# A change to a kernel

A Trainium2 kernel in Tile for eight cores. Each change is traced through the code before it is run; then its result is given, and at the end why.

## The inputs

From the reference program:

~~~python
kernel_name = 'mk_rec_standalone_d1_rec_r8_8d88cc'
_drawn_inputs = setup_float32
def setup_float32(seed: int=0):
    np.random.seed(seed)
    _w = jnp.asarray
    def _rec_inputs():
        import jax
        import jax.numpy as jnp
        _rk = jax.random.key(0)
        r_x = -0.000125008 + 0.999885 * jax.random.normal(jax.random.fold_in(_rk, 1), (2048, 32, 64), jnp.float32)
        return r_x
    r_x = _rec_inputs()
    def _L0_rec_setup():
        import jax, jax.numpy as jnp
        import numpy as np
        B, N_FEAT, D = (2048, 32, 64)
        HID1, HID2, HOF = (1024, 512, 64)
        OUT = 1
        N_PAIRS = N_FEAT * (N_FEAT - 1) // 2
        EPS = 1e-05
        def _batchnorm(h, g, beta):
            m = jnp.mean(h, axis=0)
            v = jnp.var(h, axis=0)
            return g * (h - m) * jax.lax.rsqrt(v + EPS) + beta
        _IU, _JU = np.triu_indices(N_FEAT, k=1)
        key = jax.random.key(0)
        ks = jax.random.split(key, 16)
        s = 0.02
        return {'x': jax.random.normal(ks[0], (B, N_FEAT, D), dtype=jnp.float32), 'W1': jax.random.normal(ks[1], (N_FEAT * D, HID1), dtype=jnp.float32) * s, 'b1': jnp.zeros((HID1,), jnp.float32), 'g1': jnp.ones((HID1,), jnp.float32), 'beta1': jnp.zeros((HID1,), jnp.float32), 'W2': jax.random.normal(ks[2], (HID1, HID2), dtype=jnp.float32) * s, 'b2': jnp.zeros((HID2,), jnp.float32), 'g2': jnp.ones((HID2,), jnp.float32), 'beta2': jnp.zeros((HID2,), jnp.float32), 'W3': jax.random.normal(ks[3], (HID2, HOF), dtype=jnp.float32) * s, 'b3': jnp.zeros((HOF,), jnp.float32), 'Wc': jax.random.normal(ks[4], (HOF + N_PAIRS, OUT), dtype=jnp.float32) * s, 'bc': jnp.zeros((OUT,), jnp.float32)}
    _L0_rec_all = _L0_rec_setup()
    _L0_rec_in = {k: v for k, v in _L0_rec_all.items() if k in ('W1', 'b1', 'g1', 'beta1', 'W2', 'b2', 'g2', 'beta2', 'W3', 'b3', 'Wc', 'bc')}
    del _L0_rec_all
    return {'r_x': r_x, 'L0_rec_W1': _L0_rec_in['W1'], 'L0_rec_b1': _L0_rec_in['b1'], 'L0_rec_g1': _L0_rec_in['g1'], 'L0_rec_beta1': _L0_rec_in['beta1'], 'L0_rec_W2': _L0_rec_in['W2'], 'L0_rec_b2': _L0_rec_in['b2'], 'L0_rec_g2': _L0_rec_in['g2'], 'L0_rec_beta2': _L0_rec_in['beta2'], 'L0_rec_W3': _L0_rec_in['W3'], 'L0_rec_b3': _L0_rec_in['b3'], 'L0_rec_Wc': _L0_rec_in['Wc'], 'L0_rec_bc': _L0_rec_in['bc']}
def setup_float32(seed=0):
    import zlib
    import numpy as np
    out = dict(_drawn_inputs(seed))
    spreads = {'L0_rec_b1': (0.0, 2.0),
     'L0_rec_g1': (1.0, 0.6),
     'L0_rec_beta1': (0.0, 2.0),
     'L0_rec_b2': (0.0, 2.0),
     'L0_rec_g2': (1.0, 0.6),
     'L0_rec_beta2': (0.0, 0.8),
     'L0_rec_b3': (0.0, 2.0)}
    factors = {'L0_rec_W1': 2.777, 'L0_rec_W2': 2.77, 'L0_rec_W3': 2.716}
    for name, (base, spread) in spreads.items():
        noise = np.random.default_rng([zlib.crc32(name.encode()), seed]).standard_normal(out[name].shape)
        drawn = base * np.exp(spread * noise) if base else spread * noise
        out[name] = jnp.asarray(drawn.astype(out[name].dtype))
    for name, factor in factors.items():
        out[name] = (out[name] * factor).astype(out[name].dtype)
    return out
def setup_inputs():
    return {k: jnp.asarray(v).astype(jnp.bfloat16) for k, v in setup_float32(0).items()}
~~~

## The kernel

This version passes the check below.

~~~python
import numpy as np
import concourse.bass as bass
from concourse import mybir
F32 = mybir.dt.float32
BF = mybir.dt.bfloat16
ACTF = mybir.ActivationFunctionType
ALU = mybir.AluOpType
AX = mybir.AxisListType
B, NF, D = 2048, 32, 64
H1, H2, HOF = 1024, 512, 64
EPS = 1e-5
def input_shard_spec():
    return {"r_x": (("core_a", "core_b", "hbm"), None, None)}
def _constants():
    iu, ju = np.triu_indices(NF, k=1)
    a = np.zeros((128, 4, 32), np.float32)
    b = np.zeros((128, 4, 32), np.float32)
    for p in range(496):
        a[p // 4, p % 4, iu[p]] = 1.0
        b[p // 4, p % 4, ju[p]] = 1.0
    r = np.arange(128)
    mask = (r[:, None] % 4 == r[None, :] % 4).astype(np.float32)
    expand = np.zeros((128, 128), np.float32)
    expand[r // 4, r] = 1.0
    return np.concatenate([a.reshape(128, 128), b.reshape(128, 128), mask, expand], axis=1)
def kernel(tc, ins, outs):
    nc = tc.nc
    import ml_dtypes
    x = ins["r_x"].rearrange("b n d -> b (n d)")
    W1, W2, W3, Wc = (ins["L0_rec_" + n] for n in ("W1", "W2", "W3", "Wc"))
    const = nc.inline_tensor(_constants().astype(ml_dtypes.bfloat16), name="pair_consts")
    ident = nc.inline_tensor(np.eye(36).astype(ml_dtypes.bfloat16), name="ident36")
    with tc.sbuf_pool(name="sb", bufs=1) as sb, tc.psum_pool(name="ps", bufs=1) as ps:
        def T(shape, dt, name, **kw):
            return sb.tile(shape, dt, name=name, **kw)
        def P(shape, tag, bufs, dt=F32):
            return ps.tile(shape, dt, name=tag, tag=tag, bufs=bufs)
        xr = [T([128, 8, 256], BF, "xr0"), T([128, 8, 256], BF, "xr1")]
        xall = T([128, 8, 512], BF, "xall")
        xt = [T([128, 256, 2], BF, f"xt{t}") for t in range(8)]
        xp = [T([128, 256, 2], BF, f"xp{t}") for t in range(8)]
        pr = [T([128, 256, 2], BF, f"pr{t}") for t in range(8)]
        w1 = [T([128, 2, H1], BF, f"w1_{t}") for t in range(8)]
        w2 = [T([128, 2, H2], BF, f"w2_{i}") for i in range(4)]
        w3 = T([128, 4, HOF], BF, "w3")
        wcb = T([128, HOF], BF, "wcb")
        wp = T([124, 4], BF, "wp")
        b3r = T([1, HOF], BF, "b3r")
        bcr = T([1, 1], BF, "bcr")
        cst = T([128, 512], BF, "cst")
        idt = T([36, 36], BF, "idt")
        prow = T([36, 128], BF, "prow")
        par = T([128, 36], F32, "par")
        zero = T([128, 512], BF, "zero")
        h = [T([128, 256], BF, f"h{i}") for i in range(8)]
        hn = [T([128, 256], BF, f"hn{i}") for i in range(8)]
        h2 = [T([128, 256], BF, f"h2_{i}") for i in range(3)]
        h2h = [T([128, 128], BF, f"h2_3{i}") for i in range(2)]
        h2s = [T([128, 128], BF, f"h2s{i}") for i in range(2)]
        sizes = [4, 4, 2, 1, 2]
        st = [T([128, n, 6], F32, f"st{k}") for k, n in enumerate(sizes)]
        rv = [T([128, 8, n * 6], F32, f"rv{k}") for k, n in enumerate(sizes)]
        row = T([128, 64], BF, "row")
        rowA = T([32, 64], BF, "rowA")
        ones = T([128, 128], F32, "ones")
        onesb = T([128, 32], BF, "onesb")
        epsT = T([128, 1], F32, "epsT")
        with tc.manual_schedule(), tc.collective(
            replica_groups=[list(range(8))],
            shared_outs=[r[:] for r in rv] + [rowA[:]], sems=6,
        ) as cc:
            sy, ac, po = nc.sync, nc.scalar, nc.gpsimd
            def load_x(c):
                for q in range(4):
                    sy.dma_start(out=xr[c][32 * q:32 * q + 32, :, :],
                                 in_=x[:, 512 * q + 256 * c:512 * q + 256 * c + 256].rearrange("(g p) k -> p g k", p=32))
            W1v = W1.rearrange("(q t j e) h -> t q j e h", q=4, t=8, j=32, e=2)
            def load_w1(t, e, lo=0, hi=H1):
                sy.dma_start(out=w1[t][:, e, lo:hi], in_=W1v[t, :, :, e, lo:hi])
            load_x(0)
            load_w1(0, 0, 0, 512)
            load_w1(0, 0, 512, H1)
            load_w1(0, 1)
            for t in range(1, 4):
                load_w1(t, 0)
                load_w1(t, 1)
            load_x(1)
            for lo in (0, 512):
                for t in range(4, 8):
                    for e in range(2):
                        load_w1(t, e, lo, lo + 512)
                if lo == 0:
                    sy.dma_start(out=cst[:], in_=const[:, :])
            po.dma_start(out=idt[:], in_=ident[:, :])
            nc.scalar.preload_act_table(ACTF.Sqrt)
            r0 = 0
            for nme, n in (("b1", 8), ("g1", 8), ("beta1", 8), ("b2", 4), ("g2", 4), ("beta2", 4)):
                po.dma_start(out=prow[r0:r0 + n, :], in_=ins["L0_rec_" + nme][:].rearrange("(r c) -> r c", c=128))
                r0 += n
            po.dma_start(out=wp[:], in_=Wc[HOF:HOF + 496, 0].rearrange("(p c) -> p c", c=4))
            def load_w2(i):
                sy.dma_start(out=w2[i][:], in_=W2[256 * i:256 * i + 256, :].rearrange("(c p) n -> p c n", p=128))
            def load_output_weights():
                sy.dma_start(out=wcb[:], in_=Wc[0:HOF, 0].unsqueeze(0).to_broadcast([128, HOF]))
                sy.dma_start(out=w3[:], in_=W3.rearrange("(u p) j -> p u j", p=128))
                sy.dma_start(out=b3r[:], in_=ins["L0_rec_b3"][:].unsqueeze(0))
                sy.dma_start(out=bcr[:], in_=ins["L0_rec_bc"][:].unsqueeze(0))
            nc.vector.memset(zero[:], 0.0)
            warm = P([128, 512], "z", 3)
            for i in range(8):
                nc.tensor.matmul(warm[:], lhsT=zero[:, 0:128], rhs=zero[:], start=True, stop=True)
            nc.vector.memset(ones[:], 1.0)
            nc.vector.memset(onesb[:], 1.0)
            nc.vector.memset(epsT[:], EPS)
            def xpose(t):
                out = xt[t][:].rearrange("p b e -> p (b e)").bitcast(F32).rearrange("p (g b) -> p g b", g=8)
                nc.vector.transpose(out=out, in_=xr[t // 4][:].bitcast(F32)[:, :, 32 * (t % 4):32 * (t % 4) + 32])
            def xpose_pairs(t):
                src = xall[:].bitcast(F32).rearrange("p g (n d) -> p g n d", n=8)[:, :, :, 4 * t:4 * t + 4]
                nc.vector.transpose(out=xp[t][:].rearrange("p b e -> p (b e)").bitcast(F32), in_=src)
            accA = [P([128, 2, 256], "acc", 4) for i in range(4)]
            def mmA(t, e, i):
                nc.tensor.matmul(accA[i % 4][:, i // 4, :], lhsT=w1[t][:, e, 128 * i:128 * i + 128],
                                 rhs=xt[t][:, :, e], start=(t == 0 and e == 0 and i < 4),
                                 stop=(t == 7 and e == 1), skip_group_check=True)
            def stepA(t, e):
                for i in range(8):
                    mmA(t, e, i)
            def flat(v):
                return v[:].rearrange("p b e -> p (b e)")
            zt, zs = {}, {}
            def pairs_mm(t):
                zt[t] = P([128, 512], "z", 3)
                nc.tensor.matmul(zt[t][:], lhsT=g[:], rhs=flat(xp[t]), start=True, stop=True)
            def pairs_copy(t):
                zs[t] = T([128, 512], BF, f"zs{t}")
                nc.scalar.copy(zs[t][:], zt[t][:])
            def pairs_mul(t, eng):
                eng.tensor_tensor(out=flat(pr[t]), in0=(zs if t in zs else zt)[t][:], in1=flat(xp[t]), op=ALU.mult)
            for t in range(4):
                xpose(t)
            for t in range(4, 8):
                xpose(t)
            for c in range(2):
                nc.scalar.copy(xall[:, 0:4, 256 * c:256 * c + 256], xr[c][:, 0:4, :])
                nc.gpsimd.tensor_copy(xall[:, 4:8, 256 * c:256 * c + 256], xr[c][:, 4:8, :])
            wb0 = T([124, 4, 32], BF, "wb0")
            u32 = T([32, 32], BF, "u32")
            g = T([128, 128], BF, "g")
            w3m = T([128, 4, HOF], F32, "w3m")
            w3c = T([128, 4], F32, "w3c")
            gw = T([128, 4], F32, "gw")
            q4 = T([128, 4], F32, "q4")
            qs = T([128, 1], F32, "qs")
            bj = T([1, HOF], F32, "bj")
            s0 = T([1, 1], F32, "s0")
            c0 = T([128, 1], F32, "c0")
            def output_weights(step):
                if step == 0:
                    nc.gpsimd.tensor_tensor(out=w3m[:], in0=w3[:], in1=wcb[:].unsqueeze(1).to_broadcast([128, 4, HOF]), op=ALU.mult)
                elif step == 1:
                    nc.vector.tensor_reduce(out=w3c[:], in_=w3m[:], axis=AX.X, op=ALU.add)
                elif step == 2:
                    nc.vector.scalar_tensor_tensor(out=bj[:], in0=b3r[:], scalar=1.0, in1=wcb[0:1, :], op0=ALU.mult, op1=ALU.mult, accum_out=s0[:])
                elif step == 3:
                    nc.vector.tensor_tensor(out=gw[:], in0=par[:, 28:32], in1=w3c[:], op=ALU.mult)
                    nc.vector.scalar_tensor_tensor(out=q4[:], in0=par[:, 32:36], scalar=1.0, in1=w3c[:], op0=ALU.mult, op1=ALU.mult, accum_out=qs[:])
                    nc.vector.tensor_tensor(out=s0[:], in0=s0[:], in1=bcr[:], op=ALU.add)
                else:
                    nc.vector.tensor_tensor(out=qs[0:1, :], in0=qs[0:1, :], in1=s0[:], op=ALU.add)
            def stepA(ts, tiles):
                for t in ts:
                    for i in tiles:
                        for e in range(2):
                            mmA(t, e, i)
            for t in range(4):
                for e in range(2):
                    for i in range(8):
                        mmA(t, e, i)
            pT = P([128, 36], "fin", 1, BF)
            nc.tensor.transpose(pT[:], prow[:], idt[:])
            nc.vector.tensor_copy(par[:], pT[:])
            for t in (4, 5):
                for e in range(2):
                    for i in range(4):
                        mmA(t, e, i)
            for t in range(5):
                xpose_pairs(t)
            stepA((6,), range(2))
            nc.vector.tensor_tensor(out=wb0[:], in0=cst[0:124, 128:256].rearrange("p (c n) -> p c n", c=4),
                                    in1=wp[:].unsqueeze(2).to_broadcast([124, 4, 32]), op=ALU.mult)
            def relu_stats(psum_ap, bias, dst, stat):
                nc.scalar.activation(dst, psum_ap, ACTF.Relu, bias=bias)
                nc.vector.bn_stats(out=stat, in_=dst)
            def send(k):
                inc = cc.remote_dma_broadcast_einops(rv[k][:], st[k][:].rearrange("p i s -> p (i s)"), remote_sem=cc.sems[k],
                                                     repeat="R p f -> S p R f")
                cc.wait_inc(cc.sems[k], inc, acquire=[rv[k][:]])
            mv, sd, rs, sl, nm, sh = ([T([128, n, 2] if m == "mv" else [128, n], F32, f"{m}{g}") for g, n in ((0, 4), (1, 4))]
                              for m in ("mv", "sd", "rs", "sl", "nm", "sh"))
            hg = {i: T([128, 256], BF, f"hg{i}") for i in (0, 4)}
            def at(i):
                return i // 4, i % 4
            def aggr(i):
                g, j = at(i)
                nc.vector.bn_aggr(out=mv[g][:, j, :], in_=rv[g][:, :, 6 * j:6 * j + 6])
            def negmean(g):
                nc.vector.tensor_scalar(out=nm[g][:], in0=mv[g][:, :, 0], scalar1=-1.0, scalar2=None, op0=ALU.mult)
            def root(g):
                nc.scalar.activation(sd[g][:], mv[g][:, :, 1], ACTF.Sqrt, bias=epsT[:], scale=1.0)
            def recip(g):
                nc.vector.reciprocal(out=rs[g][:], in_=sd[g][:])
            def slope(g):
                nc.vector.tensor_tensor(out=sl[g][:], in0=rs[g][:], in1=par[:, 8 + 4 * g:12 + 4 * g], op=ALU.mult)
            def shift(g, step):
                if step == 0:
                    nc.vector.tensor_tensor(out=sh[g][:], in0=sl[g][:], in1=nm[g][:], op=ALU.mult)
                else:
                    nc.vector.tensor_tensor(out=sh[g][:], in0=sh[g][:], in1=par[:, 16 + 4 * g:20 + 4 * g], op=ALU.add)
            def centre(i):
                g, j = at(i)
                nc.vector.tensor_scalar(out=hg[i][:], in0=h[i][:], scalar1=mv[g][:, j, 0:1], scalar2=par[:, 8 + i:9 + i],
                                        op0=ALU.subtract, op1=ALU.mult)
            def scale(i):
                g, j = at(i)
                nc.vector.tensor_scalar(out=hn[i][:], in0=hg[i][:], scalar1=rs[g][:, j:j + 1], scalar2=par[:, 16 + i:17 + i],
                                        op0=ALU.mult, op1=ALU.add)
            def norm(i, eng):
                g, j = at(i)
                a, c = sl[g][:, j:j + 1], sh[g][:, j:j + 1]
                if eng is nc.scalar:
                    eng.activation(hn[i][:], h[i][:], ACTF.Identity, bias=c, scale=a)
                else:
                    eng.tensor_scalar(out=hn[i][:], in0=h[i][:], scalar1=a, scalar2=c, op0=ALU.mult, op1=ALU.add)
            def relu1(i):
                nc.scalar.activation(h[i][:], accA[i % 4][:, i // 4, :], ACTF.Relu, bias=par[:, i:i + 1])
            def stats1(i):
                nc.vector.bn_stats(out=st[i // 4][:, i % 4, :], in_=h[i][:])
            stepA((6,), range(2, 4))
            stepA((7,), (0,))
            up = P([32, 32], "z", 3)
            for c in range(4):
                nc.tensor.matmul(up[:], lhsT=cst[0:124, 32 * c:32 * c + 32], rhs=wb0[:, c, :], start=(c == 0), stop=(c == 3))
            nc.vector.tensor_copy(u32[:], up[:])
            stepA((7,), (1, 2))
            gp = P([128, 128], "z", 3)
            nc.tensor.matmul(gp[:], lhsT=cst[0:32, 384:512], rhs=u32[:].unsqueeze(2).to_broadcast([32, 32, 4]), start=True, stop=True)
            nc.vector.tensor_tensor(out=g[:], in0=gp[:], in1=cst[:, 256:384], op=ALU.mult)
            stepA((7,), (3,))
            for t in range(5, 8):
                xpose_pairs(t)
            for i in range(4):
                relu1(i)
                stats1(i)
            nc.gpsimd.tensor_copy(w2[0][0:1, 0, 0:1], h[3][0:1, 0:1])
            send(0)
            load_w2(0)
            load_w2(1)
            load_output_weights()
            load_w2(2)
            load_w2(3)
            pairs_mm(0)
            pairs_mm(1)
            pairs_copy(0)
            pairs_copy(1)
            pairs_mul(0, nc.gpsimd)
            pairs_mul(1, nc.gpsimd)
            for t in (4, 5):
                for e in range(2):
                    for i in range(4, 8):
                        mmA(t, e, i)
            stepA((6, 7), (4,))
            for i in range(4):
                aggr(i)
            root(0)
            negmean(0)
            recip(0)
            slope(0)
            relu1(4)
            stepA((6, 7), (5,))
            shift(0, 0)
            shift(0, 1)
            stats1(4)
            norm(0, nc.vector)
            norm(1, nc.vector)
            norm(2, nc.gpsimd)
            norm(3, nc.gpsimd)
            for i in range(5, 8):
                relu1(i)
                stats1(i)
                if i < 7:
                    stepA((6, 7), (i + 1,))
            send(1)
            output_weights(0)
            pairs_mm(2)
            pairs_copy(2)
            pairs_mul(2, nc.vector)
            output_weights(1)
            output_weights(2)
            output_weights(3)
            output_weights(4)
            accU = [P([128, 256], "acc", 4) for u in range(3)] + [P([128, 128], "acc", 4)]
            def mmU(u, i):
                if u < 4:
                    n, hv = (256, hn[i][:]) if u < 3 else (128, hn[i][:, 0:128])
                else:
                    hv = hn[i][:, 128:256]
                v = min(u, 3)
                nc.tensor.matmul(accU[u][:], lhsT=w2[i // 2][:, i % 2, 128 * v:128 * v + 128], rhs=hv,
                                 start=(i == 0), stop=(i == 7))
            def stepU(i):
                for u in range(4):
                    mmU(u, i)
            for i in range(3):
                stepU(i)
                pairs_mm(3 + i)
                pairs_copy(3 + i)
                pairs_mul(3 + i, nc.gpsimd if i == 0 else nc.vector)
            stepU(3)
            for i in range(4, 8):
                aggr(i)
            root(1)
            centre(4)
            recip(1)
            negmean(1)
            slope(1)
            scale(4)
            shift(1, 0)
            shift(1, 1)
            norm(5, nc.vector)
            norm(6, nc.gpsimd)
            norm(7, nc.scalar)
            stepU(4)
            for u in range(4):
                for i in range(5, 8):
                    mmU(u, i)
            b2 = [par[:, 24 + u:25 + u] for u in range(4)]
            def relu2(u, dst, stat):
                nc.scalar.activation(dst[:], accU[u][:], ACTF.Relu, bias=b2[min(u, 3)])
                nc.vector.bn_stats(out=stat, in_=dst[:])
            relu2(0, h2[0], st[2][:, 0, :])
            accU.append(P([128, 128], "acc", 4))
            for i in range(8):
                mmU(4, i)
            finp = P([128, 65], "fin", 1)
            fin, cp = finp[:, 0:64], finp[:, 64:65]
            def mmF(lhsT, rhs_of, stop=False):
                for c in range(4):
                    nc.tensor.matmul(fin[32 * c:32 * c + 32], lhsT=lhsT, rhs=rhs_of(c), start=False, stop=stop,
                                     tile_position=(0, 32 * c), skip_group_check=True)
            nc.tensor.matmul(cp, lhsT=ones[:], rhs=qs[:], start=True, stop=False, skip_group_check=True)
            pairs_mm(7)
            pairs_mm(6)
            relu2(1, h2[1], st[2][:, 1, :])
            send(2)
            relu2(2, h2[2], st[3][:, 0, :])
            send(3)
            relu2(3, h2h[0], st[4][:, 0, :])
            relu2(4, h2h[1], st[4][:, 1, :])
            send(4)
            pairs_copy(7)
            pairs_copy(6)
            pairs_mul(7, nc.gpsimd)
            for c in range(2):
                nc.vector.tensor_scalar(out=h2s[c][:], in0=h2h[c][:], scalar1=gw[:, 3:4], scalar2=None, op0=ALU.mult)
            mvu, sdu, rsu, rg, gm = (T(shape, dt, n) for shape, dt, n in (
                ([128, 3, 2], F32, "mvu"), ([128, 3], F32, "sdu"), ([128, 3], F32, "rsu"), ([128, 3], BF, "rg"), ([128, 3], BF, "gm")))
            nc.vector.bn_aggr(out=mvu[:, 0, :], in_=rv[2][:, :, 0:6])
            nc.vector.bn_aggr(out=mvu[:, 1, :], in_=rv[2][:, :, 6:12])
            nc.vector.bn_aggr(out=mvu[:, 2, :], in_=rv[3][:])
            nc.scalar.activation(sdu[:], mvu[:, :, 1], ACTF.Sqrt, bias=epsT[:], scale=1.0)
            pairs_mul(6, nc.vector)
            nc.vector.tensor_scalar(out=gm[:], in0=mvu[:, :, 0], scalar1=-1.0, scalar2=None, op0=ALU.mult)
            mv3, sd3 = T([128, 2], F32, "mv3"), T([128, 1], F32, "sd3")
            nc.vector.bn_aggr(out=mv3[:], in_=rv[4][:].rearrange("p r (s x) -> p (r s) x", x=6))
            nc.scalar.activation(sd3[:], mv3[:, 1:2], ACTF.Sqrt, bias=epsT[:], scale=1.0)
            nc.vector.reciprocal(out=rsu[:], in_=sdu[:])
            rs3, gm3 = T([128, 1], BF, "rs3"), T([128, 1], BF, "gm3")
            nc.vector.scalar_tensor_tensor(out=gm3[:], in0=mv3[:, 0:1], scalar=-1.0, in1=gw[:, 3:4], op0=ALU.mult, op1=ALU.mult)
            with nc.allow_low_precision(reason="matmul operand"):
                nc.vector.tensor_tensor(out=rg[:], in0=rsu[:], in1=gw[:, 0:3], op=ALU.mult)
                nc.vector.reciprocal(out=rs3[:], in_=sd3[:])
            for t in (0, 1, 2, 3, 4, 5, 7, 6):
                for e in range(2):
                    mmF(onesb[:], lambda c: pr[t][:, 64 * c:64 * c + 64, e])
            for u in range(3):
                l = rg[:, u:u + 1].to_broadcast([128, 32])
                mmF(l, lambda c: h2[u][:, 64 * c:64 * c + 64])
                mmF(l, lambda c: gm[:, u:u + 1].to_broadcast([128, 64]))
            l = rs3[:].to_broadcast([128, 32])
            mmF(l, lambda c: gm3[:].to_broadcast([128, 64]))
            mmF(l, lambda c: h2s[c // 2][:, 64 * (c % 2):64 * (c % 2) + 64], stop=True)
            nc.vector.tensor_scalar(out=row[:], in0=fin, scalar1=cp, scalar2=None, op0=ALU.add)
            inc = cc.remote_dma_broadcast_einops(rowA[:], row[0:128:32, :], remote_sem=cc.sems[5], repeat="R p f -> S (R p) f")
            cc.wait_inc(cc.sems[5], inc, acquire=[rowA[:]])
            nc.sync.dma_start(out=outs[0][:, 0].rearrange("(r f) -> r f", r=32), in_=rowA[:])
~~~

## The check

Each version is built for the chip and then run in the instruction-level simulator with its race detector on. The run must end, and the outputs must be finite and agree with the reference within bounds. A version can fail by a data race, a semaphore race, a deadlock, NaN or inf, wrong values, a read of memory that it has not written, or a refusal by the build. The simulator fills memory that was never written with NaN and refuses most reads of bytes that still belong to an earlier tile. Tile gives a tile its slot at its first write; tiles of one tag take their slots in the order in which the code first writes them, while other ready work may be reordered; a deadlock over slots is found when the kernel is built.

## Change 1, to the kernel above

~~~diff
--- before.py
+++ after.py
@@ -20,16 +20,14 @@
         b[p // 4, p % 4, ju[p]] = 1.0
     r = np.arange(128)
     mask = (r[:, None] % 4 == r[None, :] % 4).astype(np.float32)
-    expand = np.zeros((128, 128), np.float32)
-    expand[r // 4, r] = 1.0
-    return np.concatenate([a.reshape(128, 128), b.reshape(128, 128), mask, expand], axis=1)
+    return np.concatenate([a.reshape(128, 128), b.reshape(128, 128), mask], axis=1)
 def kernel(tc, ins, outs):
     nc = tc.nc
     import ml_dtypes
     x = ins["r_x"].rearrange("b n d -> b (n d)")
     W1, W2, W3, Wc = (ins["L0_rec_" + n] for n in ("W1", "W2", "W3", "Wc"))
     const = nc.inline_tensor(_constants().astype(ml_dtypes.bfloat16), name="pair_consts")
-    ident = nc.inline_tensor(np.eye(36).astype(ml_dtypes.bfloat16), name="ident36")
+    ident = nc.inline_tensor(np.eye(128, 36).astype(ml_dtypes.bfloat16), name="ident36")
     with tc.sbuf_pool(name="sb", bufs=1) as sb, tc.psum_pool(name="ps", bufs=1) as ps:
         def T(shape, dt, name, **kw):
             return sb.tile(shape, dt, name=name, **kw)
@@ -44,12 +42,12 @@
         w2 = [T([128, 2, H2], BF, f"w2_{i}") for i in range(4)]
         w3 = T([128, 4, HOF], BF, "w3")
         wcb = T([128, HOF], BF, "wcb")
-        wp = T([124, 4], BF, "wp")
+        wp = T([128, 4], BF, "wp")
         b3r = T([1, HOF], BF, "b3r")
         bcr = T([1, 1], BF, "bcr")
-        cst = T([128, 512], BF, "cst")
-        idt = T([36, 36], BF, "idt")
-        prow = T([36, 128], BF, "prow")
+        cst = T([128, 384], BF, "cst")
+        idt = T([128, 36], BF, "idt")
+        prow = T([128, 128], BF, "prow")
         par = T([128, 36], F32, "par")
         zero = T([128, 512], BF, "zero")
         h = [T([128, 256], BF, f"h{i}") for i in range(8)]
@@ -91,13 +89,15 @@
                         load_w1(t, e, lo, lo + 512)
                 if lo == 0:
                     sy.dma_start(out=cst[:], in_=const[:, :])
+            nc.vector.memset(prow[:], 0.0)
+            nc.vector.memset(wp[:], 0.0)
             po.dma_start(out=idt[:], in_=ident[:, :])
             nc.scalar.preload_act_table(ACTF.Sqrt)
             r0 = 0
             for nme, n in (("b1", 8), ("g1", 8), ("beta1", 8), ("b2", 4), ("g2", 4), ("beta2", 4)):
                 po.dma_start(out=prow[r0:r0 + n, :], in_=ins["L0_rec_" + nme][:].rearrange("(r c) -> r c", c=128))
                 r0 += n
-            po.dma_start(out=wp[:], in_=Wc[HOF:HOF + 496, 0].rearrange("(p c) -> p c", c=4))
+            po.dma_start(out=wp[0:124, :], in_=Wc[HOF:HOF + 496, 0].rearrange("(p c) -> p c", c=4))
             def load_w2(i):
                 sy.dma_start(out=w2[i][:], in_=W2[256 * i:256 * i + 256, :].rearrange("(c p) n -> p c n", p=128))
             def load_output_weights():
@@ -144,8 +144,7 @@
             for c in range(2):
                 nc.scalar.copy(xall[:, 0:4, 256 * c:256 * c + 256], xr[c][:, 0:4, :])
                 nc.gpsimd.tensor_copy(xall[:, 4:8, 256 * c:256 * c + 256], xr[c][:, 4:8, :])
-            wb0 = T([124, 4, 32], BF, "wb0")
-            u32 = T([32, 32], BF, "u32")
+            wb0 = T([128, 4, 32], BF, "wb0")
             g = T([128, 128], BF, "g")
             w3m = T([128, 4, HOF], F32, "w3m")
             w3c = T([128, 4], F32, "w3c")
@@ -177,18 +176,18 @@
                 for e in range(2):
                     for i in range(8):
                         mmA(t, e, i)
-            pT = P([128, 36], "fin", 1, BF)
-            nc.tensor.transpose(pT[:], prow[:], idt[:])
+            pT = P([128, 36], "fin", 1)
+            nc.tensor.matmul(pT[:], lhsT=prow[:], rhs=idt[:], start=True, stop=True)
             nc.vector.tensor_copy(par[:], pT[:])
             for t in (4, 5):
                 for e in range(2):
                     for i in range(4):
                         mmA(t, e, i)
-            for t in range(5):
+            for t in range(6):
                 xpose_pairs(t)
             stepA((6,), range(2))
-            nc.vector.tensor_tensor(out=wb0[:], in0=cst[0:124, 128:256].rearrange("p (c n) -> p c n", c=4),
-                                    in1=wp[:].unsqueeze(2).to_broadcast([124, 4, 32]), op=ALU.mult)
+            nc.vector.tensor_tensor(out=wb0[:], in0=cst[:, 128:256].rearrange("p (c n) -> p c n", c=4),
+                                    in1=wp[:].unsqueeze(2).to_broadcast([128, 4, 32]), op=ALU.mult)
             def relu_stats(psum_ap, bias, dst, stat):
                 nc.scalar.activation(dst, psum_ap, ACTF.Relu, bias=bias)
                 nc.vector.bn_stats(out=stat, in_=dst)
@@ -238,27 +237,24 @@
                 nc.vector.bn_stats(out=st[i // 4][:, i % 4, :], in_=h[i][:])
             stepA((6,), range(2, 4))
             stepA((7,), (0,))
-            up = P([32, 32], "z", 3)
+            stepA((7,), (1,))
+            gp = P([128, 128], "z", 3)
             for c in range(4):
-                nc.tensor.matmul(up[:], lhsT=cst[0:124, 32 * c:32 * c + 32], rhs=wb0[:, c, :], start=(c == 0), stop=(c == 3))
-            nc.vector.tensor_copy(u32[:], up[:])
-            stepA((7,), (1, 2))
-            gp = P([128, 128], "z", 3)
-            nc.tensor.matmul(gp[:], lhsT=cst[0:32, 384:512], rhs=u32[:].unsqueeze(2).to_broadcast([32, 32, 4]), start=True, stop=True)
-            nc.vector.tensor_tensor(out=g[:], in0=gp[:], in1=cst[:, 256:384], op=ALU.mult)
-            stepA((7,), (3,))
-            for t in range(5, 8):
-                xpose_pairs(t)
+                nc.tensor.matmul(gp[:], lhsT=cst[:, 32 * c:32 * c + 32].unsqueeze(2).to_broadcast([128, 32, 4]),
+                                 rhs=wb0[:, c, :].unsqueeze(2).to_broadcast([128, 32, 4]), start=(c == 0), stop=(c == 3))
+            stepA((7,), (2, 3))
             for i in range(4):
                 relu1(i)
+            nc.vector.tensor_tensor(out=g[:], in0=gp[:], in1=cst[:, 256:384], op=ALU.mult)
+            for i in range(4):
                 stats1(i)
-            nc.gpsimd.tensor_copy(w2[0][0:1, 0, 0:1], h[3][0:1, 0:1])
+            for t in range(6, 8):
+                xpose_pairs(t)
+            load_output_weights()
+            nc.gpsimd.tensor_copy(w2[0][0:1, 0, 0:1], st[0][0:1, 2, 0:1])
             send(0)
-            load_w2(0)
-            load_w2(1)
-            load_output_weights()
-            load_w2(2)
-            load_w2(3)
+            for i in range(4):
+                load_w2(i)
             pairs_mm(0)
             pairs_mm(1)
             pairs_copy(0)
@@ -274,30 +270,30 @@
                 aggr(i)
             root(0)
             negmean(0)
+            output_weights(2)
             recip(0)
+            output_weights(0)
             slope(0)
             relu1(4)
             stepA((6, 7), (5,))
             shift(0, 0)
             shift(0, 1)
-            stats1(4)
             norm(0, nc.vector)
             norm(1, nc.vector)
             norm(2, nc.gpsimd)
             norm(3, nc.gpsimd)
+            stats1(4)
             for i in range(5, 8):
                 relu1(i)
                 stats1(i)
                 if i < 7:
                     stepA((6, 7), (i + 1,))
             send(1)
-            output_weights(0)
             pairs_mm(2)
             pairs_copy(2)
+            output_weights(1)
+            output_weights(3)
             pairs_mul(2, nc.vector)
-            output_weights(1)
-            output_weights(2)
-            output_weights(3)
             output_weights(4)
             accU = [P([128, 256], "acc", 4) for u in range(3)] + [P([128, 128], "acc", 4)]
             def mmU(u, i):
@@ -311,25 +307,32 @@
             def stepU(i):
                 for u in range(4):
                     mmU(u, i)
-            for i in range(3):
-                stepU(i)
-                pairs_mm(3 + i)
-                pairs_copy(3 + i)
-                pairs_mul(3 + i, nc.gpsimd if i == 0 else nc.vector)
+            stepU(0)
+            pairs_mm(3)
+            pairs_copy(3)
+            pairs_mul(3, nc.gpsimd)
+            stepU(1)
+            pairs_mm(4)
+            stepU(2)
+            pairs_mm(5)
             stepU(3)
             for i in range(4, 8):
                 aggr(i)
             root(1)
+            pairs_copy(4)
+            pairs_copy(5)
+            negmean(1)
             centre(4)
             recip(1)
-            negmean(1)
             slope(1)
             scale(4)
             shift(1, 0)
+            pairs_mul(4, nc.vector)
             shift(1, 1)
             norm(5, nc.vector)
             norm(6, nc.gpsimd)
             norm(7, nc.scalar)
+            pairs_mul(5, nc.vector)
             stepU(4)
             for u in range(4):
                 for i in range(5, 8):
~~~

### Trace

1. The diff, in order:
 - `_constants` drops `expand`, so its width goes from 512 to 384; `ident` becomes `np.eye(128, 36)`.
 - `wp`, `idt` and `prow` grow to 128 partitions; `cst` shrinks to 384 columns.
 - Memsets of `prow` and `wp` are added; the `wp` DMA writes `wp[0:124, :]`.
 - `wb0` has 128 partitions; `u32` is gone.
 - `pT` becomes an F32 matmul on tag "fin".
 - `xpose_pairs` runs t 0..5 early and 6..7 late.
 - `up` is gone; `gp` (tag "z") is accumulated by four matmuls with broadcast `lhsT` and `rhs`.
 - The `g` multiply sits between the `relu1` and `stats1` loops.
 - `load_output_weights` moves ahead of the gate copy, which now reads `st[0]`.
 - The `output_weights` steps, `stats1(4)`, `negmean(1)` and the pairs calls for t=4 and 5 are moved.

2. Constants. The concatenation is a at 0:128, b at 128:256, mask at 256:384, total 384, matching `cst = T([128, 384], ...)`. Readers are `cst[:, 32 * c:32 * c + 32]` with c up to 3 (ends at 128), `cst[:, 128:256]` and `cst[:, 256:384]`. The old reader of 384:512 is removed with the old `gp` matmul. No access runs past the tile.

3. Parameters. Does every contracted row hold data? `nc.vector.memset(prow[:], 0.0)` covers 128 rows. The DMAs fill 8+8+8+4+4+4 = 36 rows, and their overlap with the memset is a write-after-write that Tile tracks. `idt` is fully loaded from a [128, 36] tensor. out[m,n] = Σ_p prow[p,m]·eye[p,n] = prow[n,m], exact for bf16 products in fp32. Rows 36..127 contribute 0·0. `par` [128, 36] is therefore as before. The output is now F32, so it obeys the fp32 matmul output rule; 36·4 = 144 bytes fit a bank.

4. Tag "fin", one slot: `pT` first, `finp` later. `finp` is first written by the `cp` matmul with `start=True`, after `par` has been copied. Could bits left set by `pT` make `fin`'s `start=False` matmuls add to old data? Per the Trainium skill's PSUM page, the first matmul of a group clears the bits over the whole 2 KiB bank on the quadrants it writes. `cp` has `lhsT=ones[:]` with 128 columns, hence all four quadrants. Columns 0..63 are then overwritten by the first `mmF`. Closed by that `cp` line.

5. `wb0`. `wp` is zeroed on 128 rows and DMA-filled on 0..123 (496/4 = 124). Rows 124..127 of a and b are zero because p//4 reaches 123 at most. The multiply reads written, finite bytes everywhere.

6. `gp` values. Stationary index r = 4n+d, moving index 4m+d'. Each c adds Σ_p a[p,c,n]·wb0[p,c,m], so the four matmuls give U[r//4, col//4]. The old path gave U through `up`, then expand[r//4, r] and `u32` repeated 4 times: the same matrix. c=0 starts, c=3 stops, with nothing else between in that bank. Each U entry is a single pair weight, so removing the bf16 rounding in `u32` changes nothing.

7. Is a stationary operand with dims (128, 32 step 1, 4 step 0) legal? Partitions come from dim 0 and the later dims are element steps, which is the operand form the Trainium skill's SBUF page describes. Column count 128 matches the output partitions, and moving count 128 matches the output columns. The kernel already gives a step-0 `lhsT` in `mmF` and this very 3-D form as an `rhs`. The Trainium skill states no limit against it for the weight load, though its fast weight load has a column-step condition, and step 0 and 1 both lie in -1023..1024. The builder's own shape check is not printed, so some risk remains here.

8. Tag "z", three slots, in first-write order: warm 0, gp 1, zt0 2, zt1 0, zt2 1, zt3 2, zt4 0, zt5 1, zt7 2, zt6 0. Releases:
 - zt2 needs the `g` multiply, which is earlier on the vector queue.
 - zt3 needs `pairs_copy(0)`, zt4 needs `pairs_copy(1)`, zt5 needs `pairs_copy(2)`: all come on the scalar queue before `root(1)`.
 - zt7 needs `pairs_copy(3)`, also before `root(1)`.
 - zt6 needs `pairs_copy(4)`, just after `root(1)`.
 `root(1)` waits on `aggr(4..7)` and so on `send(1)`, whose inputs need PE only through `stepA((6, 7), (7,))`, printed before all `stepU`. No slot cycle.

9. Queue cycle around t=4: vector `pairs_mul(4)` waits for scalar `pairs_copy(4)`, which waits for PE `pairs_mm(4)` after `stepU(1)`, needing `hn[1]` from `norm(1, nc.vector)` earlier. Then `norm(7, nc.scalar)` waits for `shift(1, 1)`, after `pairs_mul(4)`; on scalar it lies after both copies. PE `pairs_mm(5)` follows `stepU(2)`, which needs `norm(2, nc.gpsimd)`, itself after `output_weights(0)`. That step waits only on the output-weight DMAs, already issued on sync. Every edge points backwards in program order.

10. `pairs_mul(4)` and `(5)` choose `zs` if `t in zs`; both copies were called first, so they read SBUF copies. `pr[4]` and `pr[5]` are written before the final `mmF` loop.

11. Early vector block. `xpose_pairs(5)` reads `xall`, filled by the four copies above it. `xp[6]` and `xp[7]` are written before `pairs_mm(7)` and `pairs_mm(6)`. The `g` multiply has one PSUM input, `gp`, and PE reaches `gp` after tile 1 of t=7 with only `wb0` and `cst` needed. `relu1` on scalar does not depend on `g`; `stats1` behind `g` only waits for PE.

12. The gate: `nc.gpsimd.tensor_copy(w2[0][0:1, 0, 0:1], st[0][0:1, 2, 0:1])`. `st[0]` row 2 was written by `stats1(2)`. The copied element is replaced by `load_w2(0)`, ordered behind it by the overlap on `w2[0]`. Both operands are SBUF, legal for GpSimd.

13. `output_weights` order is now 2, 0, 1, 3, 4. Step 2 needs `b3r` and `wcb` and writes `s0`. Step 0 makes `w3m`, step 1 `w3c`. Step 3 reads `par`, `w3c`, `s0` and `bcr`; step 4 `qs` and `s0`. Each name is written first, and `gw` is ready before `h2s`.

14. `stats1(4)` after `norm(3)` still precedes `send(1)`, and nothing between writes `h[4]`. `negmean(1)` reads `mv[1]` after the four `aggr`. The collectives keep their sends, indices and six semaphores; no wait is removed. The internals of `manual_schedule` and `cc` are not printed. SBUF use shrinks by the `cst` columns and `u32`.

15. Weighing: no fault was found. The riskiest new access is the 3-D broadcast `lhsT` of `gp`, supported by its 32·4 = 128 columns matching `gp = P([128, 128], "z", 3)`; next is the zero padding, closed by the two memsets. The version is expected to pass; a build refusal of that operand is the main remaining chance.

Verdict before the run: it passes the check (chance of passing: 86 in 100).

### Result

The version was refused by the build.

~~~text
AssertionError: matmul: the stationary operand (lhsT) lowers to [[384, 128], [1, 32], [0, 4]], which must be a [K, M] pattern with exactly one free dimension (got 3 dims including the partition dim); slice or rearrange lhsT so its free dims merge (the compiler back end: "RHS AP can only have one free dimension")
~~~

## Trying a fix

The message refuses the stationary operand of the `gp` matmul. In `[[384, 128], [1, 32], [0, 4]]`, 384 is the row of `cst` over 128 partitions, then come 32 columns at step 1, each repeated 4 times at step 0. Steps 1 and 0 cannot merge, so two free dimensions remain where one is allowed. The change's `cst[:, 32 * c:32 * c + 32].unsqueeze(2).to_broadcast([128, 32, 4])` set it off; the old `lhsT` slices were plain, and `mmF` broadcasts merge into one step-0 dimension. To keep the four direct matmuls, the repair must supply 128 columns per c in which column 4n+d holds a[p,c,n]. Repeating `a` four times in `_constants` gives that as a plain slice and keeps the four direct matmuls, without `expand`, `u32` or another copy. The other printed `lhsT` operands have one free dimension; the broadcast `rhs` has the form that passed before.

~~~diff
--- before.py
+++ after.py
@@ -21,5 +21,5 @@
     r = np.arange(128)
     mask = (r[:, None] % 4 == r[None, :] % 4).astype(np.float32)
-    return np.concatenate([a.reshape(128, 128), b.reshape(128, 128), mask], axis=1)
+    return np.concatenate([np.repeat(a.reshape(128, 128), 4, axis=1), b.reshape(128, 128), mask], axis=1)
 def kernel(tc, ins, outs):
     nc = tc.nc
@@ -46,5 +46,5 @@
         b3r = T([1, HOF], BF, "b3r")
         bcr = T([1, 1], BF, "bcr")
-        cst = T([128, 384], BF, "cst")
+        cst = T([128, 768], BF, "cst")
         idt = T([128, 36], BF, "idt")
         prow = T([128, 128], BF, "prow")
@@ -187,5 +187,5 @@
                 xpose_pairs(t)
             stepA((6,), range(2))
-            nc.vector.tensor_tensor(out=wb0[:], in0=cst[:, 128:256].rearrange("p (c n) -> p c n", c=4),
+            nc.vector.tensor_tensor(out=wb0[:], in0=cst[:, 512:640].rearrange("p (c n) -> p c n", c=4),
                                     in1=wp[:].unsqueeze(2).to_broadcast([128, 4, 32]), op=ALU.mult)
             def relu_stats(psum_ap, bias, dst, stat):
@@ -241,10 +241,10 @@
             gp = P([128, 128], "z", 3)
             for c in range(4):
-                nc.tensor.matmul(gp[:], lhsT=cst[:, 32 * c:32 * c + 32].unsqueeze(2).to_broadcast([128, 32, 4]),
+                nc.tensor.matmul(gp[:], lhsT=cst[:, 128 * c:128 * c + 128],
                                  rhs=wb0[:, c, :].unsqueeze(2).to_broadcast([128, 32, 4]), start=(c == 0), stop=(c == 3))
             stepA((7,), (2, 3))
             for i in range(4):
                 relu1(i)
-            nc.vector.tensor_tensor(out=g[:], in0=gp[:], in1=cst[:, 256:384], op=ALU.mult)
+            nc.vector.tensor_tensor(out=g[:], in0=gp[:], in1=cst[:, 640:768], op=ALU.mult)
             for i in range(4):
                 stats1(i)
~~~

Each `lhsT` is now 128 adjacent columns of `cst`, one free dimension, and column 128c+4n+d holds a[p,c,n], so `gp` has the intended values. The widths are 512, 128 and 128, total 768, and the readers of b and mask move to 512:640 and 640:768. `cst` grows by 768 bytes per partition, small beside the printed tiles' rough total of 110 KiB. The refusal stopped the build early, so a later fault of the reordering could still be hidden; none was found. Chance of passing: 88 in 100.

The patched version passed the check.

The run confirms that the plain 128-column slices of `cst` clear the refusal and that the reordered program passes the check; the patched version was not run on a chip. The patch cures the fault and adds no order. It gives up the narrower `cst`: the tile and its constant load now have 768 columns, against 384 in the change and 512 before it. No other printed `lhsT` needs mending.

## Why change 1 failed

The rule comes from the build's message: a stationary operand is a [K, M] pattern whose free dimensions must merge into a single one. Two dimensions that each count more than 1 merge only when the outer step equals the inner step times the inner count; here the outer step is 1 and that product is 0·4 = 0. Before the change, the old `gp` matmul took the plain `cst[0:32, 384:512]`, which held `expand`, as `lhsT` and had a broadcast only on its `rhs`, and the `up` matmuls took plain slices too.

On a chip. The build refuses this version, so no program exists and nothing reaches a chip.

The trace in hindsight. Step 7 went wrong. It put the right question and noted that "some risk remains here", but it leaned on "The kernel already gives a step-0 `lhsT` in `mmF` and this very 3-D form as an `rhs`". Those `mmF` operands, such as `rg[:, u:u + 1].to_broadcast([128, 32])` and `rs3[:].to_broadcast([128, 32])`, have one free dimension, and an `rhs` is the other operand, so neither is a precedent. The step counted 128 columns but not free dimensions. It also read the SBUF page's general operand form as approval for a weight load.

The code gave a hint, though not the rule: every `lhsT` of the passing kernel has one free dimension.

Step 15 named this operand as the riskiest and still let the count 32·4 = 128 support it. The pass of the patched version bears out the rest of the trace only as far as the check reaches.

To carry over. When a change puts a broadcast or multi-dim view on `lhsT`, lower it to step and count pairs and check that its free dims merge into one; an `rhs` of the same form, or a step-0 `lhsT` with a single free dim, is no precedent.
